# A change to a kernel

A Trainium2 kernel in raw Bass. Each change is traced through the code before it is run; then its result is given, and at the end why.

## The inputs

From the reference program:

~~~python
kernel_name = 'mk_seq_postln_d2_jaxref_r8_0f54eb'
~~~

The reference program's inputs, by name, type and shape:

~~~text
L0_attn_x: float32 [1, 2048, 128]
L0_attn_W_dkv: float32 [128, 32]
L0_attn_W_uk: float32 [32, 512]
L0_attn_W_uv: float32 [32, 512]
L0_attn_W_dq: float32 [128, 64]
L0_attn_W_uq: float32 [64, 512]
L0_attn_W_qr: float32 [64, 256]
L0_attn_W_kr: float32 [128, 32]
L0_attn_W_out: float32 [512, 128]
L0_attn_idx_wq: float32 [128, 256]
L0_attn_idx_wk: float32 [128, 64]
L0_attn_idx_w: float32 [4]
L0_attn_raw_delta: float32 [16]
L0_ffn_w_router: float32 [128, 32]
L0_ffn_w_gate: float32 [32, 128, 128]
L0_ffn_w_up: float32 [32, 128, 128]
L0_ffn_w_down: float32 [32, 128, 128]
L1_attn_gate_W: float32 [1152, 128]
L1_attn_value_W: float32 [128, 128]
L1_attn_gamma: float32 [128]
L1_attn_beta: float32 [128]
L1_ffn_Wg: float32 [8, 128]
L1_ffn_W1: float32 [8, 128, 88]
L1_ffn_W3: float32 [8, 128, 88]
L1_ffn_W2: float32 [8, 88, 128]
L1_ffn_Ws1: float32 [128, 176]
L1_ffn_Ws3: float32 [128, 176]
L1_ffn_Ws2: float32 [176, 128]
~~~

## The kernel

This version passes the check below. Parts that the changes do not touch are left out, as marked.

~~~python
from contextlib import ExitStack
import numpy as np
import concourse.bass as bass
from concourse import mybir
F32 = mybir.dt.float32
BF16 = mybir.dt.bfloat16
F16 = mybir.dt.float16
U32 = mybir.dt.uint32
ALU = mybir.AluOpType
ACT = mybir.ActivationFunctionType
P = 128
L = 2048
D = 128
NT = L // P
CKV, CQ = 32, 64
NH, DH, DR = 8, 64, 32
# ... lines 17 to 22 left out
QB = 16
NB = P // QB
# ... lines 25 to 35 left out
NXB = 4
NEW = 5
ONE_HOT = (1, 2, 4)
KTM = max(ONE_HOT, default=0) + 1
KW = 3 * DR
GW = GPB * KW
RING_G, RING_X = 21, 3
RING = RING_G + RING_X
NVS, NOH = 7, 6
# ... lines 45 to 49 left out
ROLL = 32
E1, H1 = 8, 88
HID = (E1 + 2) * H1
NHB = -(-HID // P)
HLAST = HID - P * (NHB - 1)
BLOCKS = (NHB - 1,) + tuple(range(NHB - 1))
WR = 32
CH = 512
NCH = L // CH
TPC = CH // P
LN_EPS = 1e-5
SUM_EPS = 1e-20
def keys_of(t):
    return P if t == 0 else P * t + LW
def chunks_of(t):
    return -(-keys_of(t) // CH)
def ring_order(n):
    return sum(1 for m in range(n) if m // NB not in ONE_HOT)
def hot_order(n):
    return sum(1 for m in range(n) if m // NB in ONE_HOT)
def hot_tiles(n):
# ... lines 71 to 77 stand in the diff
def index_plan():
    items = [("sum", 1, c) for c in range(chunks_of(1))]
    for t in range(1, NT):
        nxt = chunks_of(t + 1) if t + 1 < NT else 0
        at = [TOP_STEPS if t == 1 else (c + 1) * TOP_STEPS // (nxt + 1) for c in range(nxt)]
        for k in range(TOP_STEPS):
            items.append(("top", t, k))
            items += [("sum", t + 1, c) for c in range(nxt) if at[c] == k + 1]
    def cost(item):
        kind, t, i = item
        if kind == "sum":
            return 3 * 1.16 * min(CH, keys_of(t) - CH * i) / 1000 + 0.2
        return (1.04 * keys_of(t) / 1000 + 0.07) if i < TOP_STEPS - 1 else 0.1
    other = (0.0, 0.9, 1.9, 1.3, 0.0, 0.6, 0.0, 0.8)
    def hot(n):
        return 0.25 * (n // NB + 1) + 0.2 if n // NB in ONE_HOT else 0.0
    def lay(level):
        plan, done_at, top_end, n, left = {}, {0: N0}, {0: N0}, N0 + 2, 0.0
        for item in items:
            m = chunk_base(item[1]) + item[2]
            first = N0
            if item[0] == "sum":
                first = done_at[m - 1] + 2 if n >= -6 else done_at[m - 2] + 2 if m >= 2 else N0
# ... lines 101 to 120 left out
    for t in range(2, NT):
        for c in range(chunks_of(t)):
            m = chunk_base(t) + c
            last = done_at[m] - 2
            first = max(last - 1, done_at[m - 2] if m >= 2 else N0, done_at[m - 1] - 2 if m >= 1 else N0)
# ... lines 126 to 147 left out
    row = np.arange(P)
# ... lines 149 to 178 left out
def program(nc, dram, out):
    with ExitStack() as ctx:
        def sb(name, shape, dt=F32):
            return ctx.enter_context(nc.sbuf_tensor(name, shape, dt))
        def sem(name):
            return ctx.enter_context(nc.semaphore(name))
# ... lines 185 to 200 left out
        xr = sb("xr", [P, NT, D])
# ... lines 202 to 210 left out
        w_vo = sb("w_vo", [CKV, NH, D])
# ... lines 212 to 222 left out
        at = 2 * NG * P - NT * (DR + CKV) - NT * P
# ... lines 224 to 233 left out
        QF = sb("QF", [P, NH, P])
# ... lines 235 to 238 left out
        KT = sb("KT", [P, 2, GPB, P])
        S = sb("S", [P, 2, NS])
        PR = sb("PR", [P, 4, 2 * P])
# ... lines 242 to 244 left out
        OT = ot_region[0:CKV, :].rearrange("p (a b q h) -> p a b q h", a=2, b=NB, q=QB)
# ... lines 246 to 248 left out
        xa = sb("xa", [P, D])
# ... lines 250 to 276 left out
                    for i in range(len(ONE_HOT))]
        w_value = kiT[:, 0:D]
        w_gates = kiT[:, D:D * (1 + NGATE)]
        EW = 3 * EG * D
        w_ex = [region[:, EW * i:EW * (i + 1)].rearrange("p (w e n) -> p w e n", w=3, e=EG)
                for region, i in ((qiT[:, :, :].rearrange("p a n -> p (a n)"), 0),
                                  (qiT[:, :, :].rearrange("p a n -> p (a n)"), 1),
                                  (R[:, :, :, :].rearrange("p a h n -> p (a h n)"), 0),
                                  (R[:, :, :, :].rearrange("p a h n -> p (a h n)"), 1),
                                  (tab[:, :, :, :].rearrange("p a t f -> p (a t f)"), 0))]
        w_up = xT[:, 0:2 * HID].rearrange("p (a n) -> p a n", a=2)
        w_down = cq_region[:, 0:NHB * D].rearrange("p (e n) -> p e n", e=NHB)
        gamma = cq_region[:, NHB * D:(NHB + 1) * D]
        beta = cq_region[:, (NHB + 1) * D:(NHB + 2) * D]
        w_g8 = cq_region[:, (NHB + 2) * D:(NHB + 2) * D + E1]
        at = (NHB + 2) * D + E1
        spread_f = cq_region[0:WR, at:at + (NHB - 1) * P // 2]
        ident_f = cq_region[:, at + (NHB - 1) * P // 2:at + (NHB - 1) * P // 2 + P // 2]
        psK = ctx.enter_context(nc.psum_tensor("psK", [P, CH], F32))
        psX = ctx.enter_context(nc.psum_tensor("psX", [P, CH], F32))
        psS = [ctx.enter_context(nc.psum_tensor(f"psS{i}", [P, CH], F32)) for i in range(2)]
        psP = ctx.enter_context(nc.psum_tensor("psP", [P, CH], F32))
# ... lines 299 to 304 stand in the diff
            k_t k_ev s_mm s_min p_exp p_t p_cp pv orec p_nrm o_cp v_ld
            y_mm bn ln_a x1_n x1d x1_t x1_cp lg_mm lg_e rt_a rt cum_mm lg_cp rte plc slots_ready ld_l1
            kb oh oh_mm vs_t vs_cp ix_w""".split()
        s = {n: sem("s_" + n) for n in names}
        s_we = [sem(f"s_we{i}") for i in range(NEW)]
        s_sct = [sem(f"s_sct{i}") for i in range(4)]
        s_g = [sem(f"s_g{i}") for i in range(RING)]
        s_ib = [sem(f"s_ib{i}") for i in range(2)]
        index_pairs, index_steps = index_plan()
        def load_experts(sp, k):
            for i, w in enumerate(("w_gate", "w_up", "w_down")):
                sp.dma_start(w_ex[k % NEW][:, i, :, :],
                             dram[w][EG * k:EG * (k + 1)].rearrange("e h f -> h e f")).then_inc(s_we[k % NEW], 16)
        def rotary_angles(eng, link, tmp, tables):
            cd = dlt[:, 6:7, 0:HALF].to_broadcast([P, NT, HALF])
            sd = dlt[:, 7:8, 0:HALF].to_broadcast([P, NT, HALF])
            for k in tables:
                c, sn = tab[:, 2 * k, :, :], tab[:, 2 * k + 1, :, :]
                for dst, a, b, op in ((2 * k, c, sn, ALU.subtract), (2 * k + 1, sn, c, ALU.add)):
                    link(eng.tensor_tensor(tmp[:, 0, :, :], a, cd, ALU.mult))
                    link(eng.tensor_tensor(tmp[:, 1, :, :], b, sd, ALU.mult))
                    link(eng.tensor_tensor(rot[:, dst, :, :], tmp[:, 0, :, :], tmp[:, 1, :, :], op))
        def proj_banks(c):
            return [psI[0], psI[1], psK, psX] if c == 0 else [psS[1], psP, psK, psX]
# ... lines 329 to 341 left out
        for region, view, parts in (
# ... lines 343 to 347 left out
                ("OT", ot_region[:, :], (("sl", 2 * CH), ("hd", 2 * CH))),
                ("OT, before", ot_region[:, :], (("hid", 2 * EG * C0), ("sil", 2 * EG * C0))),
# ... lines 350 to 359 left out
        second_sync, second_gpsimd, second_tensor, second_scalar, second_vector = second_part(nc, dram, out, ctx, sem, strips, dict(
            cst=cst, ident=ident, xr=xr, gm=gm, slot_out=slot_out, w_ex=w_ex, s_we=s_we, load_experts=load_experts,
# ... lines 362 to 364 left out
            again=again, banks=[psK, psX, psI[0], psI[1], psS[0], psP, psS[1], psM]))
        with nc.Block() as block:
            @block.sync
            def _(sp):
# ... lines 369 to 386 left out
                sp.dma_start(xr[:, :, :], dram["x"]).then_inc(s["ld_late"], 16)
# ... lines 388 to 495 left out
            def _(pe):
# ... lines 497 to 526 left out
                for h in range(2):
                    for i in range(8):
                        t = 8 * h + i
                        mm = pe.matmul([psS[0], psM][h][:, 64 * i:64 * i + 64], xT[:, P * t:P * (t + 1)], w_kv[:, :],
                                       start=True, stop=True, skip_group_check=True)
                    mm.then_inc(s["kv_mm"], 1)
# ... lines 533 to 539 left out
                for h in range(NH):
                    mm = pe.matmul(psP[0:CQ, CKV * h:CKV * (h + 1)], w_uqT[:, h, :], w_ukT[:, h, :],
                                   start=True, stop=True, skip_group_check=True)
                mm.then_inc(s["w_mm"], 1)
                for j in range(2):
                    pe.wait_ge(s["w_cp"], 1 + j)
                    for h in range(4):
                        mm = pe.matmul(psP[0:CKV, D * h:D * (h + 1)], w_uvT[:, 4 * j + h, :], w_out[:, 4 * j + h, :],
                                       start=True, stop=True, skip_group_check=True)
                    mm.then_inc(s["w_mm"], 1)
                def q_project(t):
# ... lines 551 to 555 left out
                    if t >= 1:
                        pe.wait_ge(s["q_cp"], 2 * t)
                    pe.matmul(psM[:, :], cqT[:, P * t:P * (t + 1)], w_q[:, :], start=True,
                              stop=True).then_inc(s["q_mm"], 1)
                def q_transpose(t, j):
# ... lines 561 to 563 left out
                    else:
                        pe.wait_ge(s["q_cp"], 2 * t + 1)
                    for h in range(4):
                        mm = pe.transpose(psM[:, P * h:P * (h + 1)], QF[:, 4 * j + h, :], ident)
                    mm.then_inc(s["q_t"], 1)
                def front(n):
# ... lines 570 to 573 left out
                    if n >= 1:
                        pe.wait_ge(s["k_ev"], n)
# ... lines 576 to 579 left out
                    for j in range(GPB):
                        mm = pe.transpose(psK[0:KW, P * j:P * (j + 1)], ring[ring_order(n) % RING][:, j, :], ident)
                    mm.then_inc(s["k_t"], 1)
                def front_one_hot(n):
                    t = n // NB
                    pe.wait_ge(s["k_ev"], n)
                    pe.wait_ge(s["kb"], 7)
                    for kt in range(t + 1):
                        o = hot_tiles(n) + kt
                        pe.wait_ge(s["oh"], o + 1)
                        for part in range(3):
                            mm = pe.matmul(psK[0:KW, :], key_part[part][:, kt, :], one_hot[o % NOH],
                                           start=(kt == 0 and part == 0), stop=(kt == t and part == 2),
                                           skip_group_check=True)
                        mm.then_inc(s["oh_mm"], 1)
                def values_transpose(n):
                    for j in range(GPB):
                        mm = pe.transpose(psS[n % 2][:, 2 * P + CKV * j:2 * P + CKV * (j + 1)], KT[2 * DR:3 * DR, n % 2, j, :],
                                          ident[2 * DR:3 * DR, 2 * DR:3 * DR])
                    mm.then_inc(s["vs_t"], 1)
                def rank_transpose():
                    pe.wait_ge(s["rope"], 12)
                    pe.transpose(PX[0:2 * DR, 0:NSEL], rank_tab[0:NSEL, :, :, :].rearrange("p a k f -> p (a k f)"),
# ... lines 603 to 614 stand in the diff
                    qb = Q[:, t % 2, QB * b:QB * (b + 1), :].rearrange("p q h -> p (q h)")
                    for j in range(GPB):
                        pe.matmul(ps[32 * j:32 * j + 32, 0:P], qb[0:KW, 32 * j:32 * j + 32], KT[0:KW, n % 2, j, :],
                                  start=True, stop=True, skip_group_check=True)
                    w0 = PAD if t == 0 and b < 4 else P * t + QB * b
                    pe.matmul(ps[:, P:NS], qb[2 * DR:, :], klocT[2 * DR:, w0:w0 + WIN],
                              start=True, stop=True, skip_group_check=True).then_inc(s["s_mm"], 1)
                def p_transpose(n):
                    if n >= 1:
                        pe.wait_ge(s["p_cp"], n)
                    if n >= 2:
                        pe.wait_ge(s["o_cp"], n - 1)
                    if n // NB not in ONE_HOT:
                        keep_warm(psP, WARM_P if n + LAG_T < NT * NB else WARM_T)
                    pe.wait_ge(s["p_nrm"], n + 1)
                    for i in range(2):
                        mm = pe.transpose(psP[:, P * i:P * (i + 1)], PR[:, n % 4, P * i:P * (i + 1)], ident)
                    mm.then_inc(s["p_t"], 1)
                def weighted(n):
                    t, b = divmod(n, NB)
                    pe.wait_ge(s["p_cp"], n + 1)
                    pe.wait_ge(s["v_ld"], 16 * (5 + t))
                    if n >= 1:
                        pe.wait_ge(s["o_cp"], n)
                    o = psP[0:CKV, 2 * P:3 * P]
                    pe.matmul(o, V[:, t % 2, b, :], PT[0:WIN, n % 2, P:2 * P], start=True, stop=False,
                              skip_group_check=True)
                    if t in ONE_HOT:
                        pe.wait_ge(s["vs_cp"], hot_order(n) + 1)
                    for j in range(GPB):
                        rows = vs[hot_order(n) % NVS][:, j, :] if t in ONE_HOT \
                            else ring[ring_order(n) % RING][:, j, 2 * DR:]
                        mm = pe.matmul(o[:, 32 * j:32 * j + 32], rows,
                                       PT[:, n % 2, 32 * j:32 * j + 32], start=False, stop=(j == GPB - 1),
                                       skip_group_check=True)
# ... lines 650 to 662 stand in the diff
                    pe.wait_ge(s["x1_cp"], t + 1)
                    pe.matmul(PX[:, 0:E0], x1T[:, :], w_router[:, :], start=True, stop=True,
                              skip_group_check=True).then_inc(s["lg_mm"], 1)
                def cumulate(t):
                    pe.wait_ge(s["rt"], 5 * t + 4)
                    pe.matmul(PX[:, E0:2 * E0], cst[:, C_TRI:C_TRI + P], onehot[:, :], start=True, stop=False,
                              skip_group_check=True)
                    pe.matmul(PX[:, E0:2 * E0], ones, ohsum[:, :], start=False, stop=True,
                              skip_group_check=True).then_inc(s["cum_mm"], 1)
                for n in range(N0, N1):
                    st, b = divmod(n, NB)
                    if n > NT * NB:
                        keep_warm(psK, 2 if n < NT * NB + NB else 3)
                    if 0 <= n - LAG_T < NT * NB:
                        p_transpose(n - LAG_T)
                    if 0 <= n - LAG_W < NT * NB:
                        weighted(n - LAG_W)
                    if n == 1:
                        rank_transpose()
                    if 0 <= n < NT * NB:
                        front(n)
                    if 0 <= n - LAG_S < NT * NB:
                        scores(n - LAG_S)
                    if n == -NB:
                        for i in range(NT // 4):
                            if i == 0:
                                pe.wait_ge(s["lrot"], 2)
                                pe.wait_ge(s["lat_row"], 4)
                                pe.wait_ge(s["zeroed"], 5)
                            if i >= 2:
                                pe.wait_ge(s["lT_cp"], i - 1)
                            for j in range(4):
                                pe.transpose([psK, psP][i % 2][:, P * j:P * (j + 1)], lrow[:, 4 * i + j, :],
                                             ident).then_inc(s["lT"], 1)
# ... lines 697 to 717 stand in the diff
                def relu_pair(t, u):
                    c, pair = u // 2, u % 2
                    w = min(CH, keys_of(t) - CH * c)
                    m = 2 * chunk_base(t) + u
                    if m // 2 >= 2:
                        act.wait_ge(s["comb"], 3 * (m // 2 - 1))
                    for i in range(2):
                        act.wait_ge(s["i_mm"], 2 * m + i + 1)
                        act.activation(R[:, (m // 2) % 2, 2 * pair + i, 0:w], psI[i][:, 0:w],
                                       ACT.Relu).then_inc(s["i_relu"], 1)
                    if pair == 0:
                        if c == 0 and t >= 2:
                            act.wait_ge(s["topk"], TOP_STEPS * (t - 1))
                        act.wait_ge(s["i_relu"], 2 * m + 1)
                        act.activation(SC[:, t % 2, CH * c:CH * c + w], R[:, (m // 2) % 2, 0, 0:w], ACT.Copy,
                                       scale=w_i[:, 0:1]).then_inc(s["i_first"], 1)
                act.wait_ge(s["ld_raw"], 16)
                act.activation(dlt[:, 0, :], raw[:, :], ACT.Exp, scale=-1.0).then_inc(s["rope_a"], 1)
                act.wait_ge(s["rope"], 3)
                act.activation(dlt[:, 3, :], dlt[:, 2, :], ACT.Sin).then_inc(s["rope_a"], 1)
                act.activation(dlt[:, 4, :], dlt[:, 2, :], ACT.Sin, scale=0.5).then_inc(s["rope_a"], 1)
# ... lines 739 to 756 left out
                for dst, lat in ((grow, DR), (lrow, 2 * DR)):
                    for h in range(2):
                        src = [psS[0], psM][h][:, :].rearrange("p (t d) -> p t d", d=64)[:, :, DR:]
# ... lines 760 to 769 left out
                for j in range(2):
                    act.wait_ge(s["w_mm"], 2 + j)
                    act.activation(w_vo[:, 4 * j:4 * j + 4, :].rearrange("p h d -> p (h d)"), psP[0:CKV, :],
# ... lines 773 to 789 left out
                def q_evac(t, j):
# ... lines 791 to 793 left out
                    act.activation(Q[:, t % 2, :, 4 * j:4 * j + 4].rearrange("p q h -> p h q"),
                                   psM[:, :].rearrange("p (h q) -> p h q", h=4), ACT.Copy).then_inc(s["q_cp"], 1)
# ... lines 796 to 807 left out
                def k_copy(n):
# ... lines 809 to 813 left out
                    act.activation(KT[0:KW, n % 2, :, :].rearrange("p g i -> p (g i)"), psK[0:KW, :],
                                   ACT.Copy).then_inc(s["k_ev"], 1)
                def values_copy(n):
# ... lines 817 to 823 left out
                    act.activation(vs[m % NVS].rearrange("p j n -> p (j n)"), psS[n % 2][:, 2 * P:3 * P], ACT.Copy
                                   ).then_inc(s["vs_cp"], 1)
                def rank_copy():
# ... lines 827 to 829 left out
                    act.activation(rank_t[0:2 * DR, :], PX[0:2 * DR, 0:NSEL], ACT.Copy).then_inc(s["w_cp"], 1)
# ... lines 831 to 835 left out
                def o_copy(n):
                    t, b = divmod(n, NB)
                    act.wait_ge(s["pv"], n + 1)
                    if b == 0 and t >= 2:
                        act.wait_ge(s["y_mm"], t - 1)
                    act.activation(OT[:, t % 2, b, :, :].rearrange("p q h -> p (q h)"), psP[0:CKV, 2 * P:3 * P],
                                   ACT.Copy).then_inc(s["o_cp"], 1)
                def norm_scale(t):
                    act.wait_ge(s["bn"], 3 * t + 3)
# ... lines 845 to 848 left out
                def x1_copy(t):
                    act.wait_ge(s["x1_n"], t + 1)
                    act.activation(xr[:, t, :], x1[:, t % 4, :], ACT.Copy, scale=2.0).then_inc(s["x1d"], 1)
                    act.wait_ge(s["x1_t"], t + 1)
                    act.activation(x1T[:, :], PX, ACT.Copy).then_inc(s["x1_cp"], 1)
                def gate_exp(t):
                    act.wait_ge(s["rt"], 5 * t + 1)
                    act.activation(rex[:, :], rlog[:, :], ACT.Exp, bias=rsm[:, 0:1],
                                   accum_out=rsm[:, 1:2]).then_inc(s["lg_e"], 1)
                for n in range(N0, N1):
                    st, b = divmod(n, NB)
                    if 0 <= n - LAG_N < NT * NB:
                        p_norm(n - LAG_N)
                    if 0 <= n - LAG_E < NT * NB:
                        exps(n - LAG_E)
                        if (n - LAG_E) // NB in ONE_HOT:
                            values_copy(n - LAG_E)
                    if 0 <= n - LAG_T < NT * NB:
                        p_copy(n - LAG_T)
                    if 0 <= n - LAG_W < NT * NB:
                        o_copy(n - LAG_W)
                    if n == 2:
                        rank_copy()
                    for t, u in index_pairs.get(n - 1, ()):
                        relu_pair(t, u)
                    if 0 <= n < NT * NB:
                        k_copy(n)
                    if n == -NB:
                        for i in range(NT // 4):
                            act.wait_ge(s["lT"], 4 * i + 4)
                            act.activation(klocT[2 * DR:, PAD + CH * i:PAD + CH * (i + 1)], [psK, psP][i % 2][2 * DR:, :],
                                           ACT.Copy).then_inc(s["lT_cp"], 1)
# ... lines 881 to 887 stand in the diff
                        if b == 6:
                            q_evac(st + 1, 1)
# ... lines 890 to 899 stand in the diff
                def combine(t, c):
                    w = min(CH, keys_of(t) - CH * c)
                    m = chunk_base(t) + c
                    dst = SC[:, t % 2, CH * c:CH * c + w]
                    dve.wait_ge(s["i_first"], m + 1)
                    dve.wait_ge(s["i_relu"], 4 * (m + 1))
                    for h in range(1, NIH):
                        if h > 1:
                            dve.wait_ge(s["comb"], 3 * m + h - 1)
                        dve.scalar_tensor_tensor(out=dst, in0=R[:, m % 2, h, 0:w], scalar=w_i[:, h:h + 1], in1=dst,
                                                 op0=ALU.mult, op1=ALU.add).then_inc(s["comb"], 1)
                def index_mask(t):
                    dve.wait_ge(s["comb"], 3 * chunk_base(t + 1))
                    lo = keys_of(t) - P
                    m = C_IM0 if t == 0 else C_IM
                    dst = SC[:, t % 2, lo:lo + P]
                    dve.tensor_tensor(dst, dst, cst[:, m:m + P], ALU.add).then_inc(s["im"], 1)
                def topk_step(t, k):
                    r, what = divmod(k, 3)
                    a = SC[:, t % 2, 0:keys_of(t)]
                    if k == 0:
# ... lines 921 to 946 left out
                link(dve.tensor_scalar(dlt[:, 0, :], dlt[:, 0, :], 1.0, None, ALU.add))
                link(dve.reciprocal(dlt[:, 1, :], dlt[:, 0, :]))
                link(dve.tensor_scalar(dlt[:, 2, :], dlt[:, 1, :], float(-2 * np.pi), float(np.pi),
                                       ALU.mult, ALU.add))
                dve.wait_ge(s["rope_a"], 3)
                link(dve.tensor_tensor(dlt[:, 5, :], dlt[:, 4, :], dlt[:, 4, :], ALU.mult))
                link(dve.tensor_scalar(dlt[:, 6, :], dlt[:, 5, :], 2.0, -1.0, ALU.mult, ALU.add))
                link(dve.tensor_scalar(dlt[:, 7, :], dlt[:, 3, :], -1.0, None, ALU.mult))
                for h in range(2):
                    dve.wait_ge(s["kv_mm"], h + 1)
                    kr = [psS[0], psM][h][:, :].rearrange("p (t d) -> p t d", d=64)[:, :, 0:DR]
                    dve.tensor_scalar(kmu[:, 8 * h:8 * h + 8, :], kr, 30.0, None, ALU.min).then_inc(s["mu"], 1)
                for h in range(2):
# ... lines 960 to 962 left out
                    kr = [psS[0], psM][h][:, :].rearrange("p (t d) -> p t d", d=64)[:, :, 0:DR]
# ... lines 964 to 976 left out
                for k, (a, b, op) in enumerate(((cr, sr, ALU.subtract), (sr, cr, ALU.add))):
# ... lines 978 to 986 left out
                for i, (a, b, op) in enumerate(((m1, m2, ALU.subtract), (m2, m1, ALU.add))):
# ... lines 988 to 998 left out
                def q_rotate(t, part):
# ... lines 1000 to 1020 left out
                    dve.tensor_tensor(QF[:, :, o + HALF:o + DR], ts[:, :, 0, :], tc[:, :, 1, :],
                                      ALU.add).then_inc(s["q_chain"], 1)
# ... lines 1023 to 1042 left out
                def key_rank(n):
# ... lines 1044 to 1049 left out
                    dve.tensor_tensor(to, src, rank_t[0:KW, None, :].to_broadcast([KW, QB, NSEL]),
                                      ALU.mult).then_inc(s["k_ev"], 1)
# ... lines 1052 to 1059 left out
                    dve.tensor_tensor(key_rest, src, hi, ALU.subtract).then_inc(s["kb"], 1)
                    dve.wait_ge(s["kb"], 3)
                    dve.tensor_copy(mid, key_rest).then_inc(s["kb"], 1)
                    dve.wait_ge(s["kb"], 4)
                    dve.tensor_tensor(key_rest, key_rest, mid, ALU.subtract).then_inc(s["kb"], 1)
                    dve.wait_ge(s["kb"], 5)
                    dve.tensor_copy(lo, key_rest).then_inc(s["kb"], 1)
                    dve.wait_ge(s["kb"], 6)
                    for v in key_part:
                        ins = dve.tensor_copy(v[:, :, 0:DR], v[:, :, DR:2 * DR])
                    ins.then_inc(s["kb"], 1)
                def s_minimum(n):
                    t, b = divmod(n, NB)
                    dve.wait_ge(s["s_mm"], n + 1)
                    if n >= 2:
                        dve.wait_ge(s["p_exp"], n - 1)
                    m = C_MASK0 if t == 0 and b < 4 else C_MASK
                    dve.tensor_tensor_reduce(out=S[:, n % 2, :], in0=psS[n % 2][:, 0:NS], in1=cst[:, m:m + NS],
                                             scale=1.0, scalar=3.0e38, op0=ALU.add, op1=ALU.min,
                                             accum_out=nmin[:, n % 2:n % 2 + 1]).then_inc(s["s_min"], 1)
                def row_inverse(n):
                    dve.wait_ge(s["p_exp"], n + 1)
# ... lines 1082 to 1090 stand in the diff
                    dve.bn_aggr(out=mv[:, 0, :], in_=stats[:, 0, :]).then_inc(s["bn"], 1)
                def normalize(t):
                    dve.wait_ge(s["ln_a"], 2 * t + 2)
                    if t >= 4:
                        dve.wait_ge(s_sct[t % 4], 16 * (t // 4))
                        dve.wait_ge(s["x1d"], t - 3)
                        dve.wait_ge(s["x1_cp"], t - 3)
                    dve.tensor_scalar(x1[:, t % 4, :], xa[:, :], mv[:, 0, 0:1], lnv[:, 1, 0:1], ALU.subtract,
                                      ALU.mult).then_inc(s["x1_n"], 1)
                def route(t):
                    dve.wait_ge(s["lg_mm"], t + 1)
                    if t >= 1:
                        dve.wait_ge(s["lg_e"], t)
                    dve.tensor_copy(rlog[:, :], PX[:, 0:E0]).then_inc(s["lg_cp"], 1)
                    dve.wait_ge(s["lg_cp"], t + 1)
                    dve.max(out=r8[:, :], in_=rlog[:, :]).then_inc(s["rt_a"], 1)
                    dve.wait_ge(s["rt_a"], 4 * t + 1)
                    dve.tensor_scalar(rsm[:, 0:1], r8[:, 0:1], -1.0, None, ALU.mult).then_inc(s["rt"], 1)
                    dve.max_index(out=r8i[:, :], in_max=r8[:, :], in_values=rlog[:, :]).then_inc(s["rt"], 1)
                    dve.wait_ge(s["rt"], 5 * t + 2)
                    dve.tensor_copy(rsm[:, 2:3], r8i[:, 0:1]).then_inc(s["rt"], 1)
                    dve.wait_ge(s["rt"], 5 * t + 3)
                    dve.tensor_scalar(onehot[:, :], cst[:, C_IOTA:C_IOTA + E0], rsm[:, 2:3], None,
                                      ALU.is_equal).then_inc(s["rt"], 1)
                def place(t):
                    dve.wait_ge(s["cum_mm"], t + 1)
                    dve.tensor_tensor(ohsum[:, :], ohsum[:, :], onehot[:, :], ALU.add).then_inc(s["rt"], 1)
                    dve.tensor_tensor_reduce(out=rjunk[:, :], in0=PX[:, E0:2 * E0], in1=onehot[:, :], scale=1.0,
                                             scalar=0.0, op0=ALU.mult, op1=ALU.add,
                                             accum_out=rsm[:, 3:4]).then_inc(s["rte"], 1)
                    dve.wait_ge(s["rte"], t + 1)
                    dve.wait_ge(s["lg_e"], t + 1)
                    dve.tensor_scalar(rsm[:, 4:5], rsm[:, 3:4], float(C0), None, ALU.is_le).then_inc(s["rt_a"], 1)
                    dve.reciprocal(rsm[:, 5:6], rsm[:, 1:2]).then_inc(s["rt_a"], 1)
                    dve.scalar_tensor_tensor(out=rsm[:, 6:7], in0=rsm[:, 2:3], scalar=float(C0), in1=rsm[:, 3:4],
                                             op0=ALU.mult, op1=ALU.add).then_inc(s["rt_a"], 1)
                    dve.wait_ge(s["rt_a"], 4 * t + 4)
                    dve.tensor_tensor(gm[:, t:t + 1], rsm[:, 5:6], rsm[:, 4:5], ALU.mult).then_inc(s["plc"], 1)
                    dve.tensor_scalar(rsm[:, 7:8], rsm[:, 4:5], -2.0 * NSLOT, 2.0 * NSLOT - 1.0, ALU.mult,
                                      ALU.add).then_inc(s["plc"], 1)
                    dve.tensor_scalar(slot_out[:, t:t + 1], rsm[:, 6:7], -1.0, float(NSLOT - 1), ALU.add,
                                      ALU.min).then_inc(s["plc"], 1)
                    dve.wait_ge(s["plc"], 3 * (t + 1))
                    dve.tensor_tensor(slot_in[:, t:t + 1], rsm[:, 6:7], rsm[:, 7:8],
                                      ALU.add).then_inc(s["slots_ready"], 1)
                for n in range(N0, N1):
                    st, b = divmod(n, NB)
                    if 0 <= n + 1 < NT * NB:
# ... lines 1139 to 1144 stand in the diff
                        split_keys()
# ... lines 1146 to 1159 stand in the diff
                            combine(t, i)
                            if i == chunks_of(t) - 1:
# ... lines 1162 to 1174 stand in the diff
    w_value, w_gates, w_up, w_down = k["w_value"], k["w_gates"], k["w_up"], k["w_down"]
    gamma, beta, w_g8 = k["gamma"], k["beta"], k["w_g8"]
    spread, ident16 = k["spread"], k["ident16"]
    bank = k["banks"]
    GC = EG * C0
    xb = m["xb"].rearrange("p (a e n) -> p a e n", a=NXB, e=EG)
    yb = m["yb"].rearrange("p (a e n) -> p a e n", a=2, e=EG)
    xbT = m["xbT"].rearrange("p (a n) -> p a n", a=2)
    hid = m["hid"].rearrange("p (a n) -> p a n", a=2)
    sil = m["sil"].rearrange("p (a n) -> p a n", a=2)
    yg = m["yg"].rearrange("p (t n) -> p t n", t=NT)
    x2 = m["x2"].rearrange("p (t n) -> p t n", t=NT)
    x2T, vT = m["x2T"], m["vT"]
    sig = m["sig"].rearrange("p (a n) -> p a n", a=4)
    acc, tmp = m["acc"], (m["tmp"], m["tmp2"])
    x3 = m["x3"].rearrange("p (a t n) -> p a t n", a=2, t=TPC)
    x3T = m["x3T"].rearrange("p (a n) -> p a n", a=2)
    sl = m["sl"].rearrange("p (a n) -> p a n", a=2)
    hd = [m["hd"][:, 0:CH], m["hd"][:, CH:2 * CH], m["hd2"]]
    wT = m["wT"][0:WR, :].bitcast(BF16)
    n1 = m["n1"].rearrange("p (t n) -> p t n", t=TPC)
    s2 = m["s2"].rearrange("p (t n) -> p t n", t=TPC)
    accf = m["accf"].rearrange("p (t n) -> p t n", t=TPC)
    res = m["res"].rearrange("p (t n) -> p t n", t=TPC)
    def sb(name, shape, dt=F32):
        return ctx.enter_context(nc.sbuf_tensor(name, shape, dt))
# ... lines 1201 to 1215 left out
    names = """xbt xbt_cp gate up silu hid y_mm y_cp z ln pool_r x2_n x2_t x2_cp v_mm v_cp wrap
# ... lines 1217 to 1229 left out
    def second_sync(sp):
# ... lines 1231 to 1242 left out
        for g in range(NXB, NEG):
            load_slots(g)
            if g < NEG - 1:
                sp.wait_ge(s["y_mm"], g - NXB + 1)
# ... lines 1247 to 1251 left out
    def second_gpsimd(pool):
# ... lines 1253 to 1263 left out
        def root(n_stats):
            pool.wait_ge(s["ln"], n_stats)
            pool.tensor_scalar(rstd[:, :], mv[:, :, 1], LN_EPS, None, ALU.add).then_inc(s["pool_r"], 1)
# ... lines 1267 to 1272 left out
        for c in range(NCH):
            pool.tensor_tensor(x2[:, TPC * c:TPC * (c + 1), :], x2[:, TPC * c:TPC * (c + 1), :],
                               beta[:, None, :].to_broadcast([P, TPC, D]), ALU.add).then_inc(s["x2b"], 1)
        seen = 8 * NCH
        for j in range(-1, NCH + 1):
# ... lines 1278 to 1280 left out
            if j + 1 < NCH:
# ... lines 1282 to 1289 left out
                pool.tensor_tensor(s2, n1, x2[:, TPC * c:TPC * (c + 1), :], ALU.add).then_inc(s["lnp"], 1)
                seen += 8
                root(seen)
    def second_tensor(pe):
# ... lines 1294 to 1300 left out
        def expert_transpose(g):
# ... lines 1302 to 1304 left out
            for e in range(EG):
                mm = pe.transpose(bank[g % 2][:, C0 * e:C0 * (e + 1)], xb[0:C0, g % NXB, e, :],
                                  ident[0:C0, 0:C0])
            mm.then_inc(s["xbt"], 1)
        def expert_up(g):
# ... lines 1310 to 1313 left out
            for e in range(EG):
                mm = pe.matmul(expert_gate[g % 2][:, C0 * e:C0 * (e + 1)], w_ex[g % NEW][:, 0, e, :],
                               xbT[:, g % 2, C0 * e:C0 * (e + 1)], start=True, stop=True, skip_group_check=True)
            mm.then_inc(s["gate"], 1)
            if g >= 2:
                pe.wait_ge(s["hid"], g - 1)
            for e in range(EG):
                mm = pe.matmul(expert_linear[g % 2][:, C0 * e:C0 * (e + 1)], w_ex[g % NEW][:, 1, e, :],
                               xbT[:, g % 2, C0 * e:C0 * (e + 1)], start=True, stop=True, skip_group_check=True)
            mm.then_inc(s["up"], 1)
        def expert_down(g):
# ... lines 1325 to 1327 left out
            for e in range(EG):
                mm = pe.matmul(bank[4 + g % 2][0:C0, D * e:D * (e + 1)], hid[:, g % 2, C0 * e:C0 * (e + 1)],
                               w_ex[g % NEW][:, 2, e, :], start=True, stop=True, skip_group_check=True)
            mm.then_inc(s["y_mm"], 1)
# ... lines 1332 to 1340 left out
        for c in range(NCH):
# ... lines 1342 to 1345 left out
            for t in range(TPC):
                mm = pe.transpose(bank[c % 2][:, P * t:P * (t + 1)], x2[:, TPC * c + t, :], ident)
            mm.then_inc(s["x2_t"], 1)
# ... lines 1349 to 1368 left out
        def mixed_transpose(c):
# ... lines 1370 to 1373 left out
            for t in range(TPC):
                mm = pe.transpose(bank[0][:, P * t:P * (t + 1)], acc[:, P * t:P * (t + 1)], ident)
            mm.then_inc(s["o_t"], 1)
        def x3_transpose(c):
# ... lines 1378 to 1380 left out
            for t in range(TPC):
                mm = pe.transpose(bank[0][:, P * t:P * (t + 1)], x3[:, c % 2, t, :], ident)
            mm.then_inc(s["x3_t"], 1)
        def route_logits(c):
            pe.wait_ge(s["x3_cp"], c + 1)
            for t in range(TPC):
                mm = pe.matmul(bank[1][:, E1 * t:E1 * (t + 1)], x3T[:, c % 2, P * t:P * (t + 1)], w_g8,
                               start=True, stop=True, skip_group_check=True)
            mm.then_inc(s["lg_mm"], 1)
# ... lines 1390 to 1401 left out
        def weights_transpose(c):
# ... lines 1403 to 1407 left out
            for t in range(TPC):
                mm = pe.matmul(bank[1][0:WR, P * t:P * (t + 1)], wsplit[:, t, :], ident16,
                               start=True, stop=True, skip_group_check=True)
            mm.then_inc(s["wt_mm"], 1)
# ... lines 1412 to 1418 left out
        def ffn_down(c, i):
# ... lines 1420 to 1427 left out
            for t in range(TPC):
                mm = pe.matmul(bank[6][:, D * t:D * (t + 1)], hd[n % 3][0:rows, P * t:P * (t + 1)],
                               w_down[0:rows, BLOCKS[i], :], start=(i == 0 and t == 0), stop=(i == NHB - 1),
                               skip_group_check=True)
            mm.then_inc(s["d_mm"], 1)
# ... lines 1433 to 1453 left out
    def second_scalar(act):
# ... lines 1455 to 1459 left out
        def expert_store(g):
            act.wait_ge(s["y_mm"], g + 1)
# ... lines 1462 to 1519 left out
    def second_vector(dve):
# ... lines 1521 to 1526 left out
        for g in range(NEG):
# ... lines 1528 to 1531 left out
            if g >= 2:
                dve.wait_ge(s["y_mm"], g - 1)
            dve.tensor_tensor(hid[:, g % 2, :], sil[:, g % 2, :], (bank[3], bank[7])[g % 2][:, 0:GC],
                              ALU.mult).then_inc(s["hid"], 1)
        for c in range(NCH):
            dve.wait_ge(s_yg[c], at_yg[c] + 16 * TPC)
            for i in range(TPC):
                t = TPC * c + i
                dve.scalar_tensor_tensor(out=yg[:, t, :], in0=yg[:, t, :], scalar=gm[:, t:t + 1],
                                         in1=xr[:, t, :], op0=ALU.mult, op1=ALU.add).then_inc(s["z"], 1)
# ... lines 1542 to 1583 left out
        def mix(c, g):
# ... lines 1585 to 1588 left out
            dve.tensor_tensor(acc, acc, tmp[g % 2], ALU.add).then_inc(s["acc_done"], 1)
# ... lines 1590 to 1618 left out
        def route_top(c):
            b = 14 * c
            dve.wait_ge(s["lexp"], c + 1)
            dve.tensor_reduce(lsum[:, :], lg[:, :, :], mybir.AxisListType.X, ALU.add).then_inc(s["rt"], 1)
# ... lines 1623 to 1637 left out
        def route_weights(c):
            b = 14 * c
            dve.tensor_tensor(den[:, 0, :], t8[:, :, 0], t8[:, :, 1], ALU.add).then_inc(s["rt"], 1)
            dve.wait_ge(s["rt"], b + 9)
            dve.tensor_scalar(den[:, 0, :], den[:, 0, :], SUM_EPS, None, ALU.add).then_inc(s["rt"], 1)
# ... lines 1643 to 1653 left out
            dve.tensor_tensor(oh[:, 0, :, :], oh[:, 0, :, :], oh[:, 1, :, :], ALU.add).then_inc(s["wts"], 1)
# ... lines 1655 to 1687 left out
        def accumulate(c):
# ... lines 1689 to 1692 left out
            dve.tensor_tensor(accf, src, x3[:, c % 2, :, :], ALU.add).then_inc(s["dacc"], 1)
# ... lines 1694 to 1806 left out
~~~

## The check

Each version is built for the chip and then run in the instruction-level simulator with its race detector on. The run must end, and the outputs must be finite and agree with the reference within bounds. A version can fail by a data race, a semaphore race, a deadlock, NaN or inf, wrong values, a read of memory that it has not written, or a refusal by the build. The simulator fills memory that was never written with NaN and refuses most reads of bytes that still belong to an earlier tile.

## Change 1, to the kernel above

~~~diff
--- before.py
+++ after.py
@@ -71,7 +71,7 @@
     return sum(m // NB + 1 for m in range(n) if m // NB in ONE_HOT)
 def chunk_base(t):
     return sum(chunks_of(u) for u in range(t))
-N0, N1 = -2 * NB, NT * NB + 2 * NB
+N0, N1 = -2 * NB, NT * NB + 2 * NB + 2
 INDEX_END = NB * (NT - 2) - -1
 START_ROOM = 1.1
 TOP_STEPS = 12
@@ -299,6 +299,7 @@
         psI = [ctx.enter_context(nc.psum_tensor(f"psI{i}", [P, CH], F32)) for i in range(2)]
         psM = ctx.enter_context(nc.psum_tensor("psM", [P, CH], F32))
         PX = psX[:, 0:P]
+        PY = psS[1][:, 3 * P:4 * P]
         names = """ld_cst ld_tab ld_x ld_x2 ld_w ld_raw ld_late zeroed zslots kv_mm
             w_mm w_cp kproj kproj_cp rope_p lat_row key_l mu lrot kr_out val_out g_rot lT lT_cp rope rope_a
             i_mm i_relu i_first comb im topk idx_ready q_mm q_e q_chain qf_a q_t q_cp
@@ -603,12 +604,16 @@
                                  ident[0:NSEL, 0:NSEL]).then_inc(s["w_mm"], 1)
                 def scores(n):
                     t, b = divmod(n, NB)
-                    pe.wait_ge(s["k_ev"], n + 1)
-                    pe.wait_ge(s["q_cp"], 2 * t + 2)
                     if n >= 2:
                         pe.wait_ge(s["s_min"], n - 1)
                     if n >= 2 and (n - 2) // NB in ONE_HOT:
                         pe.wait_ge(s["vs_cp"], hot_order(n - 2) + 1)
+                    if b == 1 and t >= 2:
+                        pe.wait_ge(s["bn"], 3 * (t - 2) + 1)
+                    if b == NB - 1 and t >= 1:
+                        out_project(t - 1)
+                    pe.wait_ge(s["k_ev"], n + 1)
+                    pe.wait_ge(s["q_cp"], 2 * t + 2)
                     if t in ONE_HOT:
                         values_transpose(n)
                     ps = psS[n % 2]
@@ -650,13 +655,15 @@
                     mm.then_inc(s["pv"], 1)
                 def out_project(t):
                     pe.wait_ge(s["o_cp"], NB * (t + 1))
-                    if t >= 1:
-                        pe.wait_ge(s["rte"], t)
+                    if t == NT - 1:
+                        pe.wait_ge(s["bn"], 3 * t)
                     for h in range(NH):
-                        mm = pe.matmul(PX, OT[:, t % 2, :, :, h].rearrange("p b q -> p (b q)"), w_vo[:, h, :],
+                        mm = pe.matmul(PY, OT[:, t % 2, :, :, h].rearrange("p b q -> p (b q)"), w_vo[:, h, :],
                                        start=(h == 0), stop=(h == NH - 1), skip_group_check=True)
                     mm.then_inc(s["y_mm"], 1)
                 def x1_transpose(t):
+                    if t >= 1:
+                        pe.wait_ge(s["rte"], t)
                     pe.wait_ge(s["x1_n"], t + 1)
                     pe.transpose(PX, x1[:, t % 4, :], ident).then_inc(s["x1_t"], 1)
                 def router(t):
@@ -697,21 +704,21 @@
                     for t, u in index_pairs.get(n, ()):
                         index_pair(t, u)
                     if 0 <= st + 1 < NT:
-                        if b == 4:
+                        if b == 5:
                             q_transpose(st + 1, 0)
-                        if b == 5:
+                        if b == 6:
                             q_transpose(st + 1, 1)
                     if 0 <= st + 2 < NT and b == 7:
                         q_project(st + 2)
+                    if n == NB * (NT + 1):
+                        out_project(NT - 1)
                     if 0 <= st - 2 < NT:
-                        if b == 0:
-                            out_project(st - 2)
-                        if b == 3:
+                        if b == 5:
                             x1_transpose(st - 2)
-                        if b == 5:
+                        if b == 7:
                             router(st - 2)
-                        if b == 7:
-                            cumulate(st - 2)
+                    if 0 <= st - 3 < NT and b == 1:
+                        cumulate(st - 3)
                 second_tensor(pe)
             @block.scalar
             def _(act):
@@ -881,7 +888,7 @@
                     if 0 <= st + 1 < NT:
                         if b == 1:
                             q_softplus(st + 1)
-                        if b == 3:
+                        if b == 4:
                             q_copies(st + 1)
                         if b == 5:
                             q_evac(st + 1, 0)
@@ -890,10 +897,10 @@
                     if 0 <= st - 2 < NT:
                         if b == 2:
                             norm_scale(st - 2)
-                        if b == 4:
+                        if b == 6:
                             x1_copy(st - 2)
-                        if b == 6:
-                            gate_exp(st - 2)
+                    if 0 <= st - 3 < NT and b == 1:
+                        gate_exp(st - 3)
                 second_scalar(act)
             @block.vector
             def _(dve):
@@ -1082,9 +1089,10 @@
                     if n >= 2:
                         dve.wait_ge(s["p_nrm"], n - 1)
                     dve.reciprocal(rinv[:, n % 2:n % 2 + 1], psumr[:, n % 4:n % 4 + 1]).then_inc(s["orec"], 1)
-                def add_and_stats(t):
+                def add_inputs(t):
                     dve.wait_ge(s["y_mm"], t + 1)
-                    dve.tensor_tensor(xa[:, :], PX, xr[:, t, :], ALU.add).then_inc(s["bn"], 1)
+                    dve.tensor_tensor(xa[:, :], PY, xr[:, t, :], ALU.add).then_inc(s["bn"], 1)
+                def row_stats(t):
                     dve.wait_ge(s["bn"], 3 * t + 1)
                     dve.bn_stats(out=stats[:, 0, :], in_=xa[:, :]).then_inc(s["bn"], 1)
                     dve.wait_ge(s["bn"], 3 * t + 2)
@@ -1139,6 +1147,8 @@
                         g_rotate(n + 1)
                     if 0 <= n - LAG_M < NT * NB:
                         s_minimum(n - LAG_M)
+                    if b == 0 and 0 <= st - 2 < NT:
+                        add_inputs(st - 2)
                     if 0 <= n - LAG_R < NT * NB:
                         row_inverse(n - LAG_R)
                     if n == 1:
@@ -1146,14 +1156,16 @@
                     if 0 <= n < NT * NB and n // NB in ONE_HOT:
                         key_rank(n)
                     if 0 <= st + 1 < NT:
-                        if b == 1:
+                        if b == 0:
                             q_min(st + 1)
                         if b == 2:
                             q_rotate(st + 1, 0)
                         if b == 3:
                             q_rotate(st + 1, 1)
                     if 0 <= st - 2 < NT:
-                        if b == 6:
+                        if b == 3:
+                            normalize(st - 2)
+                        if b == 7:
                             route(st - 2)
                     for kind, t, i in index_steps.get(n, ()):
                         if kind == "sum":
@@ -1162,13 +1174,10 @@
                                 index_mask(t)
                         else:
                             topk_step(t, i)
-                    if 0 <= st - 2 < NT:
-                        if b == 1:
-                            add_and_stats(st - 2)
-                        if b == 2:
-                            normalize(st - 2)
-                        if b == 7:
-                            place(st - 2)
+                    if 0 <= st - 2 < NT and b == 0:
+                        row_stats(st - 2)
+                    if 0 <= st - 3 < NT and b == 1:
+                        place(st - 3)
                 second_vector(dve)
 def second_part(nc, dram, out, ctx, sem, m, k):
     cst, ident, xr, gm, w_ex, s_we = k["cst"], k["ident"], k["xr"], k["gm"], k["w_ex"], k["s_we"]
~~~

### Trace

1. Hunks in order.
- `N1` grows by 2. `PY = psS[1][:, 3 * P:4 * P]` is new.
- `scores` moves its `k_ev`/`q_cp` waits down, adds a `bn` wait at b == 1, and calls `out_project(t - 1)` at b == 7.
- `out_project` writes PY instead of PX. It drops its `rte` wait and adds a `bn` wait for the last tile; `x1_transpose` takes the `rte` wait.
- PE: `q_transpose` goes to b 5 and 6, `x1_transpose` to 5, `router` to 7, `cumulate` to b 1 one stage later. `out_project(NT - 1)` sits at n == NB*(NT+1).
- ACT: `q_copies` to 4, `x1_copy` to 6, `gate_exp` to the next stage's b 1.
- DVE: `add_and_stats` is split. `add_inputs` follows `s_minimum` at b 0 and `row_stats` ends b 0. `q_min` goes to 0, `normalize` to 3, `route` to 7, `place` to the next stage's b 1.

2. PY bytes. psS[1] is one 2 KiB bank of 512 fp32. Values use columns 256 to 383 (`2 * P + CKV * j`, four groups) and PY uses 384 to 511. `s_minimum` reads `0:NS`; since the passing code puts values at 256, NS lies at or below that. `tensor_tensor(xa, PY, xr)` has one PSUM input and one SBUF input, so it is legal on the Vector engine.

3. Accumulation bits. The first of eight matmuls has `start=True` and clears the whole bank's bits, as the Trainium skill's PSUM page states. Is another group open there? Score matmuls and transposes are each complete alone, and the eight run back to back. The later `start=True` of scores clears bits, not PY's data. The sum is sound.

4. Bank use before PY is written. For t = 1, `out_project(0)` runs in `scores(15)`, on psS[1]. It follows `s_min >= 14`, so `s_minimum(13)` has read the bank, and `vs_cp >= hot_order(13) + 1`, so ACT has copied values 13. The earlier PY reader is covered at b == 1: `scores(17)` waits `bn >= 1`, which is `add_inputs(0)`. A middle trip, t = 8: `scores(65)` waits `bn >= 19`, the add of tile 6, and `scores(71)` writes tile 7. These close both write hazards.

5. Does the Vector read of PY meet PE writing `scores(15)` in that bank? `y_mm` rises before those matmuls, so that wait alone does not exclude them. `add_inputs(0)` is issued at n = 16, directly after `s_minimum(16 - LAG_M)`. With LAG_M = 1 that is `s_minimum(15)`, which waits `s_mm >= 16`, and the Vector queue is strict FIFO. The next psS[1] write is `scores(17)`, held by `bn`. LAG_M's definition is left out. The placement closes the conflict for 1, and a larger value would open it.

6. ACT against DVE. `values_copy(15)` reads psS[1] after `exps(15)`, itself presumably behind `s_min`, while `add_inputs(0)` also reads psS[1], after `s_minimum(15)` if `LAG_M` is 1. Tile 1 is in ONE_HOT. The Trainium skill's PSUM page says that reads against reads on a bank collide. Nothing printed orders these two. Lines 817 to 823 of `values_copy`, and the body of `exps`, are left out. Both are reads of disjoint columns, so no data hazard exists; only a same-time bank check could object. DVE starts the add right after the minimum, while ACT first does an exp for the strip. This stays as a risk.

7. Can `add_inputs` deadlock? It waits `y_mm >= t+1`. The increment is in `scores(8t+15)`, the very score that `s_minimum` just before it already awaited if LAG_M is 1, so no new edge arises then. `o_cp >= 8(t+1)` needs `weighted(8t+7)` first: the old code at n = 8t+16 needed LAG_W <= 9, and the new place at 8t+15+LAG_S needs LAG_W <= 8+LAG_S. That is equal for LAG_S = 1. The lags are left out.

8. Last tile. `out_project(15)` at n = 136 waits `o_cp >= 128` and `bn >= 45`. The 45 covers tiles 0 to 14, so the PY of tile 14 is read; `o_cp` 128 implies the last minimum has read its bank. DVE does `add_inputs(15)` at n = 136. `place(15)` needs st = 18, b = 1, n = 145. N1 = 146, so the loop includes it.

9. PX after the move. `x1_transpose(t)` waits `rte >= t`, which is `place(t-1)`'s read of PX. Within a tile, `router` waits `x1_cp`, and `cumulate` waits `rt >= 5t+4`, after `lg_cp`. `place(t)` at 8(t+3)+1 precedes `x1_transpose(t+1)` at 8(t+3)+5. No cycle appears.

10. The removed `rte` wait on `out_project` also ordered `normalize(t)`'s read of xa before the next add. Does that order survive? `route(t)` at b 7 waits `lg_mm`, which follows `x1_cp`, `x1_t` and `x1_n(t+1)`. So `normalize(t)` is complete before `add_inputs(t+1)` at the next b 0. The same chain protects mv.

11. Counts. `rt` is 4 in `route` and 1 in `place`; `rt_a` is 1 and 3. The order route(t), place(t), route(t+1) is kept, so `5 * t` and `4 * t` still hold. `route(t+1)` waits `lg_e >= t+1`, so rlog and rsm are free. `cum_mm`, awaited in `place(t)`, frees onehot.

12. Zero slack at b 7: DVE `route` waits for PE's `router` at the end of that iteration. Could PE's `index_pair` there need ACT of n+1? ACT's `p_copy(n+1-LAG_T)` precedes `relu_pair` and waits for PE's n+1 transpose, so that shape would already hang the passing plan in the steady state. Relus at or before n wait on combines that the plan's `done_at[m - 2]` puts earlier. DVE's `row_inverse` precedes `route`. No cycle here. `place` waiting on `cumulate` at b 1 has the same form.

13. Queries. `q_min(t)` at b 0 needs `q_project` at the previous b 7. `q_transpose(t, 0)` at b 5 follows `q_copies` at 4 and `q_rotate` at 2 and 3. ACT `q_evac` at 5 and 6 follows PE in the same iteration. `q_project` at 7 waits `q_cp >= 2 * t`, both evacuations. `scores` of the next tile waits `2 * t + 2`. psM is handed over in order.

14. ACT tail. `o_copy` at b 0 waits `y_mm >= t - 1`, which is `out_project(t-2)`, now earlier, so OT is safe. `x1_copy` overwrites xr[t] after `x1_n`, hence after the add. The gpsimd loop awaiting `slots_ready` is left out; the signal comes two iterations later than before.

15. Weighing. No certain fault is found. The riskiest new access is `add_inputs` reading PY in psS[1]. It is closed by `s_minimum(n - LAG_M)` ahead of it and `bn >= 3 * (t - 2) + 1` behind it. What remains is the pair of reads of step 6, which nothing printed orders, then the unseen lags and gpsimd order. The forecast is a pass.

Verdict before the run: it passes the check (chance of passing: 72 in 100).

### Result

The version failed with a data race.

~~~text
PsumBankConflict: PSUM bank conflict (core 0): PE WRITE(psS1) and the earlier PE WRITE(psS1) both use PSUM bank 3, partitions 0-31, and nothing orders them: the earlier instruction is PE instruction #441 and engine PE is only synchronized with PE instructions through #405. PSUM collision: two Tensor Engine matmuls from different row tiles (stationary operands at SBUF partitions 0 and 64, tiling mode 32x128) write the same PSUM bank quadrant (partitions 0-127 and 0-127) without ordering. The PE array runs different row tiles of one tiling mode concurrently; on trn2 this is NRT error 1004 (PSUM_COLLISION) at 4 or more fp32 columns per matmul and silently wrong sums at 1-2 columns.
Prior Instruction I-2533 :  PE Matmult out=[dt.float32@psS1_set+384:[[512, 128], [1, 128]]] in=[dt.float32@w_vo_set+896:[[1024, 32], [1, 128]], dt.float32@ot_region_set+7:[[2048, 32], [8, 128]]] start_tensor_calc=False stop_tensor_calc=True tile_size=(32, 128) tile_position=(0, 0)  update:S[s_y_mm]++1
Current Instruction I-2536 :  PE Matmult wait:S[s_q_cp]>=4 out=[dt.float32@psS1_set+256:[[512, 128], [1, 32]]] in=[dt.float32@cst_set+72128:[[1126, 32], [1, 32]], dt.float32@KT_set+66048:[[1024, 32], [1, 128]]] start_tensor_calc=True stop_tensor_calc=True is_transpose=True tile_size=(32, 128) tile_position=(64, 0) 
~~~

## Trying a fix

The message names two PE writes to `psS1`. I-2533 is the last `out_project` matmul: `w_vo` on partitions 0-31, output at column 384, raising `y_mm`. I-2536 is `values_transpose`: `KT` from partition 64, output at column 256. Calling `out_project(t - 1)` inside `scores` put both row tiles in one bank with no completion wait between them, and queue order does not suffice. For tile 1, `out_project(0)` raises `y_mm` to 1, so PE must see `t` before going on. In `scores`, that wait also shields the `klocT` matmul of tiles outside `ONE_HOT`. The same bank may have a cross-engine gap: `values_copy(15)` on ACT and `add_inputs(0)` on DVE both read it, and nothing printed orders them. In case it does, ACT awaits `bn`, since the reverse wait would likely hold DVE for a later ACT iteration.

~~~diff
--- before.py
+++ after.py
@@ -613,4 +613,5 @@
                     if b == NB - 1 and t >= 1:
                         out_project(t - 1)
+                        pe.wait_ge(s["y_mm"], t)
                     pe.wait_ge(s["k_ev"], n + 1)
                     pe.wait_ge(s["q_cp"], 2 * t + 2)
@@ -822,4 +823,6 @@
                                    ACT.Copy).then_inc(s["k_ev"], 1)
                 def values_copy(n):
+                    if n % NB == NB - 1:
+                        act.wait_ge(s["bn"], 3 * (n // NB - 1) + 1)
                     m = hot_order(n)
                     act.wait_ge(s["vs_t"], m + 1)
~~~

The `y_mm` wait is met by matmuls already issued, so it cannot deadlock and orders both row tiles. The `bn` wait counts 1, 4 and 10 for tiles 1, 2 and 4, the adds of tiles 0, 1 and 3. Those adds follow the minimum that ACT likely awaits already, so no cycle is expected. The remaining risks are the unseen lags, which decide whether `add_inputs` meets a score write, and a plan shifted by the new order. A pass is likelier. Chance of passing: 75 in 100.

The patched version failed with a data race.

~~~text
PsumBankConflict: PSUM bank conflict (core 0): PE WRITE(psS1) and the earlier DVE READ(psS1) both use PSUM bank 3, partitions 0-31, and nothing orders them: the earlier instruction is DVE instruction #262 and engine PE is only synchronized with DVE instructions through #253. Two engines may not access one 2048-byte PSUM bank within the same 32-partition quadrant at the same time, reads included and whether or not their bytes overlap (here partitions 0-127 on DVE and 0-127 on PE): the bank is one single-ported RAM per partition and the hardware does not arbitrate. On trn2 the NEFF runs to completion and NRT reports TRAINIUM_NC_ERROR_TYPE_PSUM_COLLISION (NRT_EXEC_COMPLETED_WITH_ERR, code 1004), a colliding read can return corrupted data and a colliding Activation or DVE write is mostly dropped; measured for every pairing of a PE write, an Activation read or write and a DVE read or write in one block, clean across quadrants and across banks. Order the two with a semaphore wait, or put them on different banks. (neuron-cc's scheduler fences such pairs, in a pass concourse does not run; Ti
~~~

### A second try, on top of the first

The first fault is gone; another it hid now shows. The message, cut at its end, gives DVE #262 as the read of `psS1`, PE knowing DVE only through #253. A read by `add_inputs(0)` fits: `y_mm` reaches 1 and DVE reads PY while `scores(15)` still has writes for that bank. The line `if b == 0 and 0 <= st - 2 < NT:` puts the add at n = 16, after `s_minimum(16 - LAG_M)`. Were `LAG_M` 1, that minimum would await `s_mm >= 16` and exclude this, so it is likely 2. The add belongs directly after the minimum of strip 15, whatever `LAG_M` is, with `row_stats` behind it. A PE wait on `bn` would instead stall the scores until DVE reached the add.

~~~diff
--- before.py
+++ after.py
@@ -1151,6 +1151,7 @@
                     if 0 <= n - LAG_M < NT * NB:
                         s_minimum(n - LAG_M)
-                    if b == 0 and 0 <= st - 2 < NT:
-                        add_inputs(st - 2)
+                    drained = n - LAG_M
+                    if drained % NB == NB - 1 and 0 <= drained // NB - 1 < NT:
+                        add_inputs(drained // NB - 1)
                     if 0 <= n - LAG_R < NT * NB:
                         row_inverse(n - LAG_R)
@@ -1178,6 +1179,6 @@
                         else:
                             topk_step(t, i)
-                    if 0 <= st - 2 < NT and b == 0:
-                        row_stats(st - 2)
+                    if drained % NB == NB - 1 and 0 <= drained // NB - 1 < NT:
+                        row_stats(drained // NB - 1)
                     if 0 <= st - 3 < NT and b == 1:
                         place(st - 3)
~~~

The minimum of strip 15 awaits `s_mm >= 16`, so the add follows every write of `scores(15)`, and `scores(17)` still awaits `bn`. The add awaits nothing newer than that minimum did. Tile 15 is added at n = 135 + `LAG_M`, inside the loop. With `LAG_M` 2 or 3 `row_stats` precedes `normalize` at b 3; with 4 the version would hang. A further hidden conflict in left-out lines remains possible. Chance of passing: 80 in 100.

The patched version passed the check.

The pass confirms both orders together: the `y_mm` wait for the row tiles, and the add placed behind the last minimum. The patched version was not run on a chip. The second message, as printed, does not name its two instructions; that its read is the one of `add_inputs(0)` is inferred from the pass. `LAG_M` of 2 remains a guess at a left-out line; at 1 the second try would have changed nothing, so the two results exclude 1. With a larger lag the adds of the first try came before the minimum of the strip, not behind it as that try said. And "whatever `LAG_M` is" holds for the add only: at 4, `row_stats` would come too late. No run tested the ACT wait alone. The two reads need some order, because reads of one bank quadrant by two engines collide too; the reverse direction was not tried. That the `klocT` matmul needed shielding was not shown either: the rule is for row tiles of one tiling mode, and no printed line puts the score matmuls, which read 96 partitions from 0 or those from 64 up, in the 32-row mode of `out_project`.

## Why change 1 failed

The Trainium skill's PSUM page gives both rules: software must order writes from different row tiles of one tiling mode in a bank quadrant, and no two engines may use the same quadrant of one bank at the same time. Disjoint columns do not help, so both hazards are real on a chip. Before the change `PX` lay in `psX`, apart from the scores, and `x1_transpose` overwrote it only after `x1_n`, hence after the add.

The trace in hindsight. Step 5 saw that `y_mm` rises before the matmuls of `scores(15)`, but tested only Vector's read against them, not PE's own earlier writes. Step 4 checked the bank before the `PY` write and at the later `scores(17)`, so "These close both write hazards" left out the writes issued right behind it. Step 3's "run back to back" answers the accumulation bits, not concurrent row tiles. The printed lines gave the case: `OT` is `ot_region[0:CKV, :]` with `CKV` = 32, and the transpose reads `KT[2 * DR:3 * DR, ...]`, partitions 64 to 95.

Step 5 also said that a larger `LAG_M` would open the conflict with Vector's read, and the second run bears that out. Step 15 named the right access, `add_inputs`, as the riskiest, but called it "closed by `s_minimum(n - LAG_M)`", which made a fact of an assumed lag. A placement tied to the strip itself needs no such assumption.

The ACT and Vector reads of step 6 appear in no report. Its "so no data hazard exists" does not follow from disjoint columns all the same: the second message says that a colliding read can return corrupted data, whether or not the bytes overlap. The patched version orders them.

To carry over. When a matmul group is moved into a PSUM bank that other TensorE instructions write, compare the start partitions of their operands with those of the other writes to that bank, not only the ones just before and after it. Where they are different row tiles of one tiling mode and the outputs share a quadrant, look for a semaphore wait on completion or an explicit drain, because queue order alone does not protect the bank. Then check that each other engine's access to the same quadrants of the bank, reads included, is ordered against all those writes and against the accesses of the remaining engines, without assuming a lag that is not shown.
